# A change to a kernel

A Trainium2 kernel in raw Bass. Each change is traced through the code before it is run; then its result is given, and at the end why.

## The inputs

From the reference program:

~~~python
kernel_name = 'mk_gnn_resnorm_d4_gnn_r8_202e2d'
~~~

The reference program's inputs, by name, type and shape:

~~~text
x: float32 [256, 768]
src: int32 [4096]
dst: int32 [4096]
edge_type_3: int32 [4096]
L0_gnn_query_embs: float32 [8, 64, 768]
L0_gnn_W_rel1: float32 [3, 768, 768]
L0_gnn_W_root1: float32 [768, 768]
L0_gnn_b1: float32 [768]
L0_gnn_W_rel2: float32 [3, 768, 768]
L0_gnn_W_root2: float32 [768, 768]
L0_gnn_b2: float32 [768]
L0_gnn_Wg: float32 [768, 1536]
L0_gnn_bg: float32 [768]
L0_gnn_Wq: float32 [768, 1536]
L0_gnn_bq: float32 [768]
L1_gnn_W1: float32 [768, 768]
L1_gnn_b1: float32 [768]
L1_gnn_W2: float32 [768, 768]
L1_gnn_b2: float32 [768]
L2_gnn_W: float32 [768, 768]
L2_gnn_b: float32 [768]
L3_gnn_W1: float32 [3, 768, 768]
L3_gnn_q1: float32 [768, 4]
L3_gnn_k1: float32 [768, 4]
L3_gnn_b1: float32 [768]
L3_gnn_W2: float32 [3, 768, 768]
L3_gnn_q2: float32 [768, 1]
L3_gnn_k2: float32 [768, 1]
L3_gnn_b2: float32 [768]
~~~

## The kernel

This version passes the check below. Parts that the changes do not touch are left out, as marked.

~~~python
from contextlib import ExitStack
import concourse.bass as bass
from concourse import mybir
P = 128
N = 256
NM = N // P
F = 768
FC = F // P
FH = F // 2
E = 4096
EC = E // P
R = 3
B = 8
NB = N // B
L = 64
LH = 32
NJ = 4
JS = NB // NJ
STEPS = B * JS
HEADS = (4, 1)
BANKS = 8
RING_PRE = 3
RING_POST = 5
HOT = 4
ATT = 4
BIG = 1e30
EPS = 1e-5
EPS_Z = 1e-16
SLOPE = 0.2
ALU = mybir.AluOpType
ACT = mybir.ActivationFunctionType
AX = mybir.AxisListType
F32 = mybir.dt.float32
F32R = mybir.dt.float32r
F16 = mybir.dt.float16
BF16 = mybir.dt.bfloat16
I32 = mybir.dt.int32
WEIGHTS = (["WgT_q"] + [f"Wrel1_{r}" for r in range(R)] + ["Wroot1", "WgT_h", "WqT_h", "WqT_q"]
           + [f"Wrel2_{r}" for r in range(R)] + ["Wroot2", "WgT_h", "WqT_h", "WqT_q"]
           + ["gcn1", "gcn2"] + [f"W1T_{r}" for r in range(R)] + ["gcn3"] + [f"W2T_{r}" for r in range(R)]
           + [f"W1_{r}" for r in range(R)] + [f"W2_{r}" for r in range(R)])
PRE = 15
def weight_slot(i):
    return i % RING_PRE if i < PRE else (i - PRE) % RING_POST
def weight_before(i):
    for k in range(i - 1, -1, -1):
        if weight_slot(k) == weight_slot(i):
            return k
    return None
def weight_uses(i):
    return sum(weight_slot(k) == weight_slot(i) for k in range(i + 1))
def plan_tiles():
    t = [(("A", m, h), "AV"[h]) for m in range(NM) for h in range(2)]
    t += [(("qg", c, h), "V") for c in range(4) for h in range(2)]
    for g in range(2):
# ... lines 56 to 58 left out
        t += [(("Y", g, r, m, h), "AV"[h]) for r in range(R) for m in range(NM) for h in range(2)]
        t += [(("agg", g, c), "AV"[c % 2]) for c in range(FC)]
        t += [(("hg", g, m, h), "V") for m in range(NM) for h in range(2)]
        t += [(("alpha", g, c), "A") for c in range(FC)]
    t += [(("back", m, h), "V") for m in range(NM) for h in range(2)]
    t += [(("xT", 0, c), "AV"[c % 2]) for c in range(FC)]
    t += [(("Yg", 0, m, h), "AV"[h]) for m in range(NM) for h in range(2)]
    t += [(("agg", 2, c), "AV"[c % 2]) for c in range(FC)]
    t += [(("Yg", 1, m, h), "AV"[h]) for m in range(NM) for h in range(2)]
    t += [(("out", 0, m, h), "V") for m in range(NM) for h in range(2)]
    t += [(("wqk", 0), "A")]
    t += [(("xT", 1, c), "AV"[c % 2]) for c in range(FC)]
    t += [(("Yg", 2, m, h), "AV"[h]) for m in range(NM) for h in range(2)]
    t += [(("out", 1, m, h), "V") for m in range(NM) for h in range(2)]
    t += [(("wqk", 1), "A")]
    t += [(("xT", 2, c), "AV"[c % 2]) for c in range(FC)]
    for k in range(2):
        t += [(("QN", k), "A"), (("KT", k), "A")]
# ... lines 77 to 85 left out
TILES = plan_tiles()
NUMBER = {name: i for i, (name, _) in enumerate(TILES)}
DRAINS = {name: sum(e == TILES[i][1] for _, e in TILES[:i + 1]) for name, i in NUMBER.items()}
def build(nc, a, out):
    ctx = ExitStack()
    with ctx:
        def sem(name):
            return ctx.enter_context(nc.semaphore(name))
        def sb(name, shape, dt=F32, stack=ctx):
            return stack.enter_context(nc.sbuf_tensor(name, shape, dt))
        W = sb("weight_slots", [P, RING_PRE, FC, F])
        HA = sb("colsA", [P, FC, N])
        HB = sb("colsB", [P, FC, N])
        XT = sb("x_cols", [P, FC, N])
        QX = sb("qi_cols_or_x_rows", [P, NM * F])
        TY = sb("tanh_cols_or_y_rows", [P, NM * F])
        Y = sb("products", [P, NM, R, F])
        Acnt = sb("edge_counts", [P, NM, R, N])
        AnT = sb("mean_weights_T", [P, NM, R, N])
        AgT = sb("gcn_weights_T", [P, NM, N])
        ident = sb("ident", [P, P])
        sel = sb("gate_select", [P, JS, P], F32R)
        ones4 = sb("ones_per_node", [P, NJ])
        bcol = sb("bias_cols", [P, 5, FC])
        qk = [sb(f"qk{k}", [P, FC, 2 * HEADS[k]]) for k in range(2)]
        wqk = [sb(f"wqk{k}", [P, FC, R * 2 * HEADS[k]]) for k in range(2)]
        QN = sb("q_of_node", [P, NM, R * 2 * HEADS[0]])
        KT = sb("k_rows", [R * 2 * HEADS[0], N])
        idxf = sb("edge_floats", [P, 3, EC])
        comb = sb("edge_rel_src", [P, EC])
        cnt = sb("counts", [P, NM, 8])
# ... lines 117 to 120 left out
        early, late = ExitStack(), ExitStack()
        Mt = sb("gate_moving", [P, B, 2, F], F32R, early)
        qrep = sb("q_replicated", [P, 2, 2, F], F32, early)
        att = sb("gate_attention", [P, ATT, 2, F], F32, early)
        early.close()
        Wx = sb("weight_slots_late", [P, RING_POST - RING_PRE, FC, F], F32, late)
        U = sb("edge_scores", [P, NM, HEADS[0], R, N], F32, late)
        PT = sb("edge_weights_T", [P, NM, HEADS[0], R, N], F32, late)
        late.close()
        def flat(t):
            return t[:, :, :].rearrange("p c n -> p (c n)")
# ... lines 132 to 143 left out
        hg_hi = [Y[:, 0, m, :] for m in range(NM)]
        hg_lo = [Y[:, 1, m, :] for m in range(NM)]
        qiT = QX[:, :].rearrange("p (c n) -> p c n", c=FC)
# ... lines 147 to 149 left out
        yrows = TY[:, :].rearrange("p (m f) -> p m f", m=NM)
        brow = flat(XT).rearrange("p (m f) -> p m f", m=NM)
        xplus = [[Y[:, m, 2, :] for m in range(NM)]] * 2 + [
            [flat(HB)[:, m * F:(m + 1) * F] for m in range(NM)]]
        hide = AnT
        elu_m = U[:, 0, 0:2, :, :].rearrange("p h r n -> p (h r n)")
        Mt_graph = Mt[:, :, :, :].rearrange("p b h f -> p b (h f)")
        ps = ctx.enter_context(nc.psum_tensor("ps", [P, BANKS, 512], F32))
        gsum = [ps[:, 3 * i:3 * i + 3, :].rearrange("p b n -> p (b n)") for i in range(2)]
        gqi = [ps[:, 6 + i, 0:FC * NB].rearrange("p (c n) -> p c n", c=FC) for i in range(2)]
        def wslot(i):
            s = weight_slot(i)
            return W[:, s, :, :] if s < RING_PRE else Wx[:, s - RING_PRE, :, :]
        def psum(name, width, parts=P):
            return ps[0:parts, NUMBER[name] % BANKS, 0:width]
        tile_full = sem("tile_full")
        drained = {"A": sem("drained_by_act"), "V": sem("drained_by_dve")}
# ... lines 167 to 172 left out
        const_made = sem("const_made")
# ... lines 174 to 180 left out
        qg_hi_ready = sem("qg_hi_ready")
        qg_placed = sem("qg_placed")
        hg_hi_ready = sem("hg_hi_ready")
        hg_in = [sem(f"hg_in{b}") for b in range(B)]
        hg_placed = sem("hg_placed")
        qrep_in = [sem(f"qrep_in{u}") for u in range(2)]
        sum_ready = sem("sum_ready")
        sig_ready = sem("sig_ready")
        prod_ready = sem("prod_ready")
        prods_summed = sem("prods_summed")
        qi_copied = sem("qi_copied")
        tanh_ready = sem("tanh_ready")
        h_out = sem("h_out")
        dve_chain = sem("dve_chain")
# ... lines 195 to 207 left out
        def wait_drained(eng, *names):
            most = {}
            for name in names:
                e = TILES[NUMBER[name]][1]
                most[e] = max(most.get(e, 0), DRAINS[name])
            for e, n in most.items():
                eng.wait_ge(drained[e], n)
        def wait_full(eng, name):
            eng.wait_ge(tile_full, NUMBER[name] + 1)
        @block.sync
        def _(sp):
            for k, name in enumerate(("dst", "src", "etype")):
                sp.dma_start(idx[:, k, :], a[name].rearrange("(p c) -> p c", p=P)).then_inc(ints_in, 16)
            def load(i):
                before = weight_before(i)
                if before is not None:
                    sp.wait_ge(weights_used, before + 1)
                sp.dma_start(wslot(i), a[WEIGHTS[i]].rearrange("(c p) n -> p c n", p=P)).then_inc(
                    weight_in[weight_slot(i)], 16)
            qT_rows = a["qT"].rearrange("(c p) n -> p c n", p=P)
            for k in range(2):
                sp.dma_start(qT[k], qT_rows[:, 3 * k:3 * k + 3, :]).then_inc(q_in, 16)
            sp.dma_start(bg_row[:, :], a["bg"]).then_inc(small_in, 16)
            load(0)
            sp.dma_start(XT[:, :, :], a["xT"].rearrange("(c p) n -> p c n", p=P)).then_inc(x_in, 16)
            load(1)
            sp.dma_start(bcol[:, :, :], a["bias_cols"]).then_inc(small_in, 16)
            for k in range(2):
                sp.dma_start(qk[k][:, :, :], a[f"qk{k}"]).then_inc(small_in, 16)
            q_rows = a["q"].rearrange("(b h l) f -> b l h f", h=2, l=LH)
            def place_q(g, b, u):
                for n in range(NJ):
                    sp.dma_start(qrep[n * LH:(n + 1) * LH, u, :, :],
                                 q_rows[bass.ds(b, 1), :, :, :].rearrange("o l h f -> (o l) h f")).then_inc(
                        qrep_in[u], 16)
            for i in range(2, 9):
                load(i)
            for g in range(2):
                if g == 1:
                    for i in range(9, PRE + 1):
                        load(i)
                for u in range(2):
                    if g == 1:
                        sp.wait_ge(prod_ready, STEPS + JS * (u - 1))
                    place_q(g, u, u)
                with sp.Fori(1, B // 2) as i2:
                    for u in range(2):
                        sp.wait_ge(prod_ready, i2 * (2 * JS) + (STEPS * g + JS * (u - 1)))
                        place_q(g, i2 * 2 + u, u)
            for i in range(PRE + 1, len(WEIGHTS)):
                if i == PRE + RING_PRE:
                    sp.wait_ge(h_out, 2 * FC + 1)
                    for k in range(2):
                        sp.dma_start(brow[:, k, :], a[f"brow{k}"].partition_broadcast(P)).then_inc(brow_in, 16)
                load(i)
                if WEIGHTS[i] == "W2T_2":
                    sp.wait_ge(xplus_ready, 1)
                    sp.dma_start(brow[:, 0, :], a["brow2"].partition_broadcast(P)).then_inc(brow_in, 16)
            for m in range(NM):
                sp.wait_ge(x_ready, NM * 3 + m + 1)
                sp.dma_start(out[m * P:(m + 1) * P, :], xrows[:, m, :]).then_inc(out_done, 16)
            sp.wait_ge(out_done, 16 * NM)
        @block.gpsimd
        def _(pool):
            pool.iota(iota_i, [[1, F]], base=0, channel_multiplier=0).then_inc(iota_made, 1)
            pool.memset(ident[:, :], 0.0).then_inc(const_made, 1)
            pool.memset(ones4[:, :], 0.0).then_inc(const_made, 1)
            pool.wait_ge(const_made, 2)
            pool.affine_select(out=ident[:, :], in_=ident[:, :], compare_op=ALU.not_equal, fill=1.0, base=0,
                               pattern=[[-1, P]], channel_multiplier=1).then_inc(const_made, 1)
            for n in range(NJ):
                pool.wait_ge(const_made, 3 + n)
                pool.memset(ones4[n * LH:(n + 1) * LH, n:n + 1], 1.0).then_inc(const_made, 1)
            pool.wait_ge(const_made, 7)
            pool.memset(ones_row[:, :], 1.0).then_inc(const_made, 1)
            pool.wait_ge(const_made, 8)
            pool.memset(epsc[:, :], EPS).then_inc(const_made, 1)
            wait_drained(pool, ("qg", 3, 1))
            for part, rows in ((0, qg_hi), (1, qg_lo)):
                for b2 in range(2):
                    for h in range(2):
                        p0 = (2 * b2 + h) * LH
                        dst = Mt[part * LH:(part + 1) * LH, b2:B:2, h, :].bitcast(F32)
                        pool.dma_start(dst, rows[p0:p0 + LH, :, :]).then_inc(qg_placed, 16)
            pool.wait_ge(qg_placed, 16 * 8)
            pool.sem_inc(prods_summed, ATT)
            for g in range(2):
                for m in range(NM):
                    wait_drained(pool, ("hg", g, m, 1))
                    for q in range(B // NM):
                        b = m * (B // NM) + q
                        for part, rows in ((2, hg_hi), (3, hg_lo)):
                            for h in range(2):
                                pool.dma_start(Mt[part * LH:(part + 1) * LH, b, h, :].bitcast(F32),
                                               rows[m][q * NB:(q + 1) * NB, :]).then_inc(hg_in[b], 16)
                for b in range(B):
                    pool.wait_ge(hg_in[b], 64 * (g + 1))
                    pool.sem_inc(hg_placed, 1)
            for k in range(3):
                pool.wait_ge(x_ready, NM * (k + 1))
                pool.wait_ge(brow_in, 16 * (2 if k < 2 else 3))
                if k == 2:
                    wait_drained(pool, ("Yr", 0, R - 1, NM - 1, 1))
                for m in range(NM):
                    ins = pool.tensor_tensor(xplus[k][m], xrows[:, m, :], brow[:, k % 2, :], ALU.add)
                    if m == NM - 1:
                        ins.then_inc(xplus_ready, 1)
        @block.tensor
        def _(pe):
            weight = [0]
            def next_weight(name):
                i = weight[0]
                assert WEIGHTS[i] == name, (WEIGHTS[i], name)
                pe.wait_ge(weight_in[weight_slot(i)], 16 * weight_uses(i))
                weight[0] += 1
                return wslot(i)
            def acquire(name):
                i = NUMBER[name]
                if i >= BANKS:
                    wait_drained(pe, TILES[i - BANKS][0])
            def rows_half(name, cols, w, m, h, extra=None):
                acquire(name)
                if extra is not None:
                    pe.matmul(psum(name, FH), extra[0], extra[1], start=True, stop=False)
                for c in range(FC):
                    mm = pe.matmul(psum(name, FH), cols(c, m), w[:, c, h * FH:(h + 1) * FH],
                                   start=(c == 0 and extra is None), stop=(c == FC - 1))
                mm.then_inc(tile_full, 1)
                return mm
            def cols_chunk(name, c, pairs):
                acquire(name)
                for k, (w, x) in enumerate(pairs):
                    mm = pe.matmul(psum(name, N), w[:, c * P:(c + 1) * P], x,
                                   start=(k == 0), stop=(k == len(pairs) - 1))
                mm.then_inc(tile_full, 1)
            def used():
                pe.drain().then_inc(weights_used, 1)
            def of(t):
                return lambda c, m: t[:, c, m * P:(m + 1) * P]
            def edge_chunk(c, u, first, last):
                pe.wait_ge(hot_ready, c + 1)
                for m in range(NM):
                    for h in range(2):
                        mm = pe.matmul(psum(("A", m, h), FH), hot[u][:, F + m * P:F + (m + 1) * P],
                                       hot[u][:, h * FH:(h + 1) * FH], start=first, stop=last,
                                       skip_group_check=True)
                mm.then_inc(hot_used, 1)
                return mm
# ... lines 356 to 388 left out
            for g in range(2):
# ... lines 390 to 409 left out
                    for h in range(2):
                        rows_half(("hg", g, m, h), of(HA), w, m, h)
                used()
                def gate_sum(b, j, t, k):
                    if j == 0:
                        pe.wait_ge(hg_placed, b + (B * g + 1))
                    pe.wait_ge(sig_ready, t - 1)
                    for n in range(3):
                        mm = pe.matmul(gsum[k % 2][:, n * 512:(n + 1) * 512], sel[:, j, :],
                                       Mt_graph[:, bass.ds(b, 1), n * 512:(n + 1) * 512], start=True, stop=True)
                    mm.then_inc(sum_ready, 1)
                def gate_reduce(b, u, j, t, k):
                    if j == 0:
                        pe.wait_ge(qi_copied, b + B * g)
                    pe.wait_ge(prod_ready, t + 1)
                    for c in range(FC):
                        for h in range(2):
                            mm = pe.matmul(gqi[u][:, c, j * NJ:(j + 1) * NJ],
                                           att[:, k % ATT, h, c * P:(c + 1) * P], ones4[:, :],
                                           start=(h == 0), stop=(h == 1))
                    mm.then_inc(prods_summed, 1)
                def gate_pair(i2, last):
                    for k in range(2 * JS):
                        if not (last and k == 2 * JS - 1):
                            k1 = k + 1
                            gate_sum(i2 * 2 + k1 // JS, k1 % JS, i2 * (2 * JS) + (STEPS * g + k1), k1)
                        gate_reduce(i2 * 2 + k // JS, k // JS, k % JS, i2 * (2 * JS) + (STEPS * g + k), k)
                wait_drained(pe, ("hg", g, NM - 1, 1))
                pe.wait_ge(sel_made, 4)
                if g == 0:
                    pe.wait_ge(qg_placed, 16 * 8)
                pe.wait_ge(hg_placed, B * g + 1)
                for n in range(3):
                    mm = pe.matmul(gsum[0][:, n * 512:(n + 1) * 512], sel[:, 0, :],
                                   Mt_graph[:, 0, n * 512:(n + 1) * 512], start=True, stop=True)
                mm.then_inc(sum_ready, 1)
                with pe.Fori(0, B // 2 - 1) as i2:
                    gate_pair(i2, False)
                gate_pair(B // 2 - 1, True)
                wh = next_weight("WqT_h")
                wq = next_weight("WqT_q")
                pe.wait_ge(qi_copied, B * (g + 1) + 1)
                for c in range(FC):
                    cols_chunk(("alpha", g, c), c, [(wh[:, k, :], HA[:, k, :]) for k in range(FC)]
                               + [(wq[:, k, :], qiT[:, k, :]) for k in range(FC)])
# ... lines 455 to 464 left out
            def x_to_cols(k):
                pe.wait_ge(x_ready, NM * (k + 1))
                for c in range(FC):
                    acquire(("xT", k, c))
                    for m in range(NM):
                        mm = pe.transpose(psum(("xT", k, c), N)[:, m * P:(m + 1) * P],
                                          xrows[:, m, c * P:(c + 1) * P], ident[:, :])
                    mm.then_inc(tile_full, 1)
                wait_drained(pe, ("xT", k, FC - 1), ("xT", k, FC - 2))
            def gcn_product(k, name, x):
                w = next_weight(name)
                for m in range(NM):
                    for h in range(2):
                        rows_half(("Yg", k, m, h), of(x), w, m, h)
                used()
                wait_drained(pe, ("Yg", k, 1, 0), ("Yg", k, 1, 1))
            def gcn_rows(k, slot):
                for m in range(NM):
                    for h in range(2):
                        acquire(("out", k, m, h))
                        for s in range(NM):
                            mm = pe.matmul(psum(("out", k, m, h), FH), AgT[:, s, m * P:(m + 1) * P],
                                           Y[:, s, slot, h * FH:(h + 1) * FH], start=(s == 0), stop=(s == NM - 1))
                        mm.then_inc(tile_full, 1)
            def qk_weights(k):
                C = 2 * HEADS[k]
                acquire(("wqk", k))
                for r in range(R):
                    w = next_weight(f"W{k + 1}T_{r}")
                    for c in range(FC):
                        o = c * R * C + r * C
                        for f in range(FC):
                            mm = pe.matmul(psum(("wqk", k), 512)[:, o:o + C], w[:, f, c * P:(c + 1) * P],
                                           qk[k][:, f, :], start=(f == 0), stop=(f == FC - 1))
                    if r == R - 1:
                        mm.then_inc(tile_full, 1)
                    used()
            x_to_cols(0)
            gcn_product(0, "gcn1", HB)
            wait_drained(pe, ("AgT", 1))
            for c in range(FC):
                cols_chunk(("agg", 2, c), c, [(Y[:, s, 0, :], AgT[:, s, :]) for s in range(NM)])
            wait_drained(pe, ("agg", 2, FC - 1), ("agg", 2, FC - 2))
            gcn_product(1, "gcn2", HA)
            gcn_rows(0, 1)
            qk_weights(0)
            x_to_cols(1)
            gcn_product(2, "gcn3", HB)
            gcn_rows(1, 0)
            qk_weights(1)
            x_to_cols(2)
            for k in range(2):
                H, C = HEADS[k], 2 * HEADS[k]
                x = (HB, HA)[k]
                if k == 1:
                    pe.wait_ge(h_out, 2 * FC + 2)
                wait_drained(pe, ("wqk", k))
                acquire(("QN", k))
                for m in range(NM):
# ... lines 524 to 559 left out
                for m in range(NM):
                    for h in range(2):
                        name = ("att", m, h) if k == 0 else ("out", 2, m, h)
                        acquire(name)
                        D = F // H if k == 0 else FH
# ... lines 565 to 582 left out
        def _(act):
            def drain_copy(name, dst, src):
                wait_full(act, name)
                act.activation(dst, src, ACT.Copy).then_inc(drained["A"], 1)
# ... lines 587 to 595 left out
            for g in range(2):
# ... lines 597 to 609 left out
                for m in range(NM):
                    for h in range(2):
                        wait_full(act, ("hg", g, m, h))
                        act.activation(hg_hi[m][:, h * FH:(h + 1) * FH].bitcast(F32R), psum(("hg", g, m, h), FH),
                                       ACT.Copy).then_inc(hg_hi_ready, 1)
                with act.Fori(0, B // 2) as i2:
                    for k in range(2 * JS):
                        act.wait_ge(sum_ready, i2 * (2 * JS) + (STEPS * g + k + 1))
                        act.wait_ge(prods_summed, i2 * (2 * JS) + (STEPS * g + k + 1))
                        act.activation(att[:, k % ATT, :, :].rearrange("p h f -> p (h f)"), gsum[k % 2],
                                       ACT.Sigmoid).then_inc(sig_ready, 1)
                act.wait_ge(qi_copied, B * (g + 1) + 1)
                act.activation(TY[:, :], QX[:, :], ACT.Tanh).then_inc(tanh_ready, 1)
                for c in range(FC):
                    wait_full(act, ("alpha", g, c))
                    act.activation(alpha[:, c, :], psum(("alpha", g, c), N), ACT.Sigmoid,
                                   bias=bcol[:, 2, c:c + 1]).then_inc(drained["A"], 1)
            def layer_norm_std(k):
                for m in range(NM):
                    act.wait_ge(var_ready, NM * k + m + 1)
                    act.activation(mv[:, m, 2:3], mv[:, m, 1:2], ACT.Sqrt, bias=epsc[:, :]).then_inc(std_ready, 1)
            def drain_x(k):
                for c in range(0, FC, 2):
                    drain_copy(("xT", k, c), HB[:, c, :], psum(("xT", k, c), N))
            def drain_gcn(k, slot):
                for m in range(NM):
                    drain_copy(("Yg", k, m, 0), Y[:, m, slot, 0:FH], psum(("Yg", k, m, 0), FH))
            act.wait_ge(const_made, 9)
            layer_norm_std(0)
            drain_x(0)
# ... lines 640 to 643 left out
                               bias=bcol[:, 3, c:c + 1]).then_inc(drained["A"], 1)
            drain_gcn(1, 1)
            layer_norm_std(1)
            drain_copy(("wqk", 0), wqk[0][:, :, :].rearrange("p c n -> p (c n)"), psum(("wqk", 0), FC * R * 2 * HEADS[0]))
            drain_x(1)
            drain_gcn(2, 0)
            layer_norm_std(2)
            drain_copy(("wqk", 1), wqk[1][:, :, :].rearrange("p c n -> p (c n)"), psum(("wqk", 1), FC * R * 2 * HEADS[1]))
            drain_x(2)
            for k in range(2):
                H, C = HEADS[k], 2 * HEADS[k]
                drain_copy(("QN", k), QN[:, :, 0:R * C], psum(("QN", k), NM * R * C).rearrange("p (m c) -> p m c", m=NM))
                drain_copy(("KT", k), KT[0:R * C, :], psum(("KT", k), N, R * C))
                wait_drained(act, ("KT", k))
                for i in range((H * R + 1) // 2):
                    wait_full(act, ("Kb", k, i))
# ... lines 660 to 665 left out
                def exps(m):
                    act.wait_ge(nmax_ready, NM * k + m + 1)
                    for h in range(H):
                        v = U[:, m, h, :, :].rearrange("p r n -> p (r n)")
                        act.activation(v, v, ACT.Exp, bias=smx[:, m, 1, h:h + 1]).then_inc(e_ready, 1)
# ... lines 671 to 689 left out
        def _(dve):
            links = [0]
            def link(ins):
                links[0] += 1
                ins.then_inc(dve_chain, 1)
                dve.wait_ge(dve_chain, links[0])
            def drain_copy(name, dst, src):
                wait_full(dve, name)
                dve.tensor_copy(dst, src).then_inc(drained["V"], 1)
            dve.sem_inc(qi_copied, 1)
            dve.wait_ge(ints_in, 48)
            dve.wait_ge(iota_made, 1)
            dve.tensor_copy(iota_h, iota_i)
# ... lines 703 to 705 left out
            def one_hots(c, u, wait):
                if wait:
                    dve.wait_ge(hot_used, c - (HOT - 1))
                dve.tensor_scalar(hot[u][:, 0:F], iota_h, comb[:, bass.ds(c, 1)], None, ALU.is_equal)
                dve.tensor_scalar(hot[u][:, F:F + N], iota_h[:, 0:N], idxf[:, 0, bass.ds(c, 1)], None,
                                  ALU.is_equal).then_inc(hot_ready, 1)
# ... lines 712 to 754 left out
            for g in range(2):
# ... lines 756 to 774 left out
                        f = slice(h * FH, (h + 1) * FH)
                        dve.tensor_tensor(hg_lo[m][:, f].bitcast(F32R), psum(("hg", g, m, h), FH), hg_hi[m][:, f],
                                          ALU.subtract).then_inc(drained["V"], 1)
                def copy_qi(b, u, t):
                    dve.wait_ge(prods_summed, t + (ATT + 1))
                    dve.tensor_copy(qiT[:, :, bass.ds(b * NB, NB)], gqi[u]).then_inc(qi_copied, 1)
                def products(i2, first):
                    for k in range(2 * JS):
                        u = k // JS
                        if k % JS == 0:
                            dve.wait_ge(qrep_in[u], i2 * (16 * NJ) + 16 * NJ * (B // 2 * g + 1))
                        dve.wait_ge(sig_ready, i2 * (2 * JS) + (STEPS * g + k + 1))
                        v = att[:, k % ATT, :, :]
                        dve.tensor_tensor(v, v, qrep[:, u, :, :], ALU.mult).then_inc(prod_ready, 1)
                        if k % JS == 1 and not (first and u == 0):
                            copy_qi(i2 * 2 + (u - 1), 1 - u, i2 * (2 * JS) + (STEPS * g + JS * u - 1))
                products(0, True)
                with dve.Fori(1, B // 2) as i2:
                    products(i2, False)
                copy_qi(B - 1, 1, STEPS * (g + 1) - 1)
                dve.wait_ge(tanh_ready, g + 1)
                link(dve.tensor_tensor(thT, thT, HA[:, :, :], ALU.subtract))
                for c in range(FC):
                    wait_drained(dve, ("alpha", g, c))
                    link(dve.tensor_tensor(alpha[:, c, :], alpha[:, c, :], thT[:, c, :], ALU.mult))
                    dve.tensor_tensor(HB[:, c, :], alpha[:, c, :], HA[:, c, :], ALU.add).then_inc(h_out, 1)
            dve.wait_ge(h_out, 2 * FC)
            dve.tensor_tensor(HA[:, :, :], HB[:, :, :], XT[:, :, :], ALU.add).then_inc(h_out, 1)
            def layer_norm(k, source, drains):
                for m in range(NM):
# ... lines 805 to 822 left out
            def y_half(m, h):
                return yrows[:, m, h * FH:(h + 1) * FH]
            def drain_x(k):
                for c in range(1, FC, 2):
                    drain_copy(("xT", k, c), HB[:, c, :], psum(("xT", k, c), N))
            def drain_gcn(k, slot):
                for m in range(NM):
                    drain_copy(("Yg", k, m, 1), Y[:, m, slot, FH:F], psum(("Yg", k, m, 1), FH))
            def residual(k):
                dve.wait_ge(xplus_ready, k + 1)
                for m in range(NM):
                    for h in range(2):
                        wait_full(dve, ("out", k, m, h))
                        dve.tensor_tensor(y_half(m, h), psum(("out", k, m, h), FH), xplus[k][m][:, h * FH:(h + 1) * FH],
                                          ALU.add).then_inc(drained["V"], 1)
                wait_drained(dve, ("out", k, 1, 1))
# ... lines 839 to 854 left out
            for k in range(2):
                H, C = HEADS[k], 2 * HEADS[k]
# ... lines 857 to 880 left out
                if k == 0:
                    D = F // H
# ... lines 883 to 909 left out
def kernel(**inputs):
# ... lines 911 to 914 left out
    def cols(w):
        return np.ascontiguousarray(np.transpose(w))
    def chunks(v):
        return np.ascontiguousarray(np.swapaxes(v.reshape(FC, P, -1), 0, 1))
# ... lines 919 to 940 left out
    a = {k: nc.dram_tensor(f"in_{k}", x.shape, mb.dt.from_np(x.dtype), kind="ExternalInput").ap()
         for k, x in arrays.items()}
    out = nc.dram_tensor("out_x", (N, F), mb.dt.float32, kind="ExternalOutput").ap()
# ... lines 944 to 947 left out
~~~

## The check

Each version is built for the chip and then run in the instruction-level simulator with its race detector on. The run must end, and the outputs must be finite and agree with the reference within bounds. A version can fail by a data race, a semaphore race, a deadlock, NaN or inf, wrong values, a read of memory that it has not written, or a refusal by the build. The simulator fills memory that was never written with NaN and refuses most reads of bytes that still belong to an earlier tile. The race detector takes semaphore waits and drains, with what follows from them, as order. Queue order serves between TensorE's matmuls and transposes, except in the row-tile case below; on another engine it does not order a compute instruction's write after an earlier compute instruction's read, whatever the distance. It also counts as data races, when nothing orders them, two engines on one PSUM bank and 32-partition quadrant, reads included; two matmuls from different row tiles of one tiling mode into one bank and quadrant; and two Pool instructions in which different Q7 cores both read or both write the same 16 partitions, the cores being counted from each operand's start partition. A wait on an engine's compute instruction covers its earlier compute instructions. Most reads of SBUF or PSUM bytes last written under another tensor's name are refused, padding included.

## Change 1, to the kernel above

~~~diff
--- before.py
+++ after.py
@@ -23,6 +23,9 @@
 RING_POST = 5
 HOT = 4
 ATT = 4
+LAG = 3
+CHUNKS = (slice(0, 512), slice(512, 2 * F))
+REDS = STEPS + LAG
 BIG = 1e30
 EPS = 1e-5
 EPS_Z = 1e-16
@@ -35,11 +38,15 @@
 F16 = mybir.dt.float16
 BF16 = mybir.dt.bfloat16
 I32 = mybir.dt.int32
-WEIGHTS = (["WgT_q"] + [f"Wrel1_{r}" for r in range(R)] + ["Wroot1", "WgT_h", "WqT_h", "WqT_q"]
-           + [f"Wrel2_{r}" for r in range(R)] + ["Wroot2", "WgT_h", "WqT_h", "WqT_q"]
-           + ["gcn1", "gcn2"] + [f"W1T_{r}" for r in range(R)] + ["gcn3"] + [f"W2T_{r}" for r in range(R)]
-           + [f"W1_{r}" for r in range(R)] + [f"W2_{r}" for r in range(R)])
-PRE = 15
+WEIGHTS = ["WgT_q"]
+GATE_AT = []
+for _g in range(2):
+    WEIGHTS += [f"Wrel{_g + 1}_{_r}" for _r in range(R)] + [f"Wroot{_g + 1}", "WgT_h"]
+    WEIGHTS += [f"W{_g + 1}T_{_r}" for _r in range(R)]
+    GATE_AT.append(len(WEIGHTS))
+    WEIGHTS += ["WqT_h", "WqT_q"]
+PRE = len(WEIGHTS)
+WEIGHTS += ["gcn1", "gcn2", "gcn3"] + [f"W1_{_r}" for _r in range(R)] + [f"W2_{_r}" for _r in range(R)]
 def weight_slot(i):
     return i % RING_PRE if i < PRE else (i - PRE) % RING_POST
 def weight_before(i):
@@ -59,6 +66,8 @@
         t += [(("Y", g, r, m, h), "AV"[h]) for r in range(R) for m in range(NM) for h in range(2)]
         t += [(("agg", g, c), "AV"[c % 2]) for c in range(FC)]
         t += [(("hg", g, m, h), "V") for m in range(NM) for h in range(2)]
+        t += [(("wqk", g), "A")]
+        t += [(("qiT", g, c), "AV"[c % 2]) for c in range(FC)]
         t += [(("alpha", g, c), "A") for c in range(FC)]
     t += [(("back", m, h), "V") for m in range(NM) for h in range(2)]
     t += [(("xT", 0, c), "AV"[c % 2]) for c in range(FC)]
@@ -66,11 +75,9 @@
     t += [(("agg", 2, c), "AV"[c % 2]) for c in range(FC)]
     t += [(("Yg", 1, m, h), "AV"[h]) for m in range(NM) for h in range(2)]
     t += [(("out", 0, m, h), "V") for m in range(NM) for h in range(2)]
-    t += [(("wqk", 0), "A")]
     t += [(("xT", 1, c), "AV"[c % 2]) for c in range(FC)]
     t += [(("Yg", 2, m, h), "AV"[h]) for m in range(NM) for h in range(2)]
     t += [(("out", 1, m, h), "V") for m in range(NM) for h in range(2)]
-    t += [(("wqk", 1), "A")]
     t += [(("xT", 2, c), "AV"[c % 2]) for c in range(FC)]
     for k in range(2):
         t += [(("QN", k), "A"), (("KT", k), "A")]
@@ -105,12 +112,12 @@
         AgT = sb("gcn_weights_T", [P, NM, N])
         ident = sb("ident", [P, P])
         sel = sb("gate_select", [P, JS, P], F32R)
-        ones4 = sb("ones_per_node", [P, NJ])
+        window = sb("ones_window", [P, 2 * P])
         bcol = sb("bias_cols", [P, 5, FC])
         qk = [sb(f"qk{k}", [P, FC, 2 * HEADS[k]]) for k in range(2)]
         wqk = [sb(f"wqk{k}", [P, FC, R * 2 * HEADS[k]]) for k in range(2)]
         QN = sb("q_of_node", [P, NM, R * 2 * HEADS[0]])
-        KT = sb("k_rows", [R * 2 * HEADS[0], N])
+        KT = window[0:R * 2 * HEADS[0], :]
         idxf = sb("edge_floats", [P, 3, EC])
         comb = sb("edge_rel_src", [P, EC])
         cnt = sb("counts", [P, NM, 8])
@@ -121,7 +128,7 @@
         early, late = ExitStack(), ExitStack()
         Mt = sb("gate_moving", [P, B, 2, F], F32R, early)
         qrep = sb("q_replicated", [P, 2, 2, F], F32, early)
-        att = sb("gate_attention", [P, ATT, 2, F], F32, early)
+        att = sb("gate_products", [P, ATT, 2, F], F32, early)
         early.close()
         Wx = sb("weight_slots_late", [P, RING_POST - RING_PRE, FC, F], F32, late)
         U = sb("edge_scores", [P, NM, HEADS[0], R, N], F32, late)
@@ -153,10 +160,12 @@
             [flat(HB)[:, m * F:(m + 1) * F] for m in range(NM)]]
         hide = AnT
         elu_m = U[:, 0, 0:2, :, :].rearrange("p h r n -> p (h r n)")
+        att_flat = [att[:, i, :, :].rearrange("p h f -> p (h f)") for i in range(ATT)]
+        qrep_flat = [qrep[:, u, :, :].rearrange("p h f -> p (h f)") for u in range(2)]
         Mt_graph = Mt[:, :, :, :].rearrange("p b h f -> p b (h f)")
         ps = ctx.enter_context(nc.psum_tensor("ps", [P, BANKS, 512], F32))
         gsum = [ps[:, 3 * i:3 * i + 3, :].rearrange("p b n -> p (b n)") for i in range(2)]
-        gqi = [ps[:, 6 + i, 0:FC * NB].rearrange("p (c n) -> p c n", c=FC) for i in range(2)]
+        gqi = [ps[:, 6 + h, 0:FH] for h in range(2)]
         def wslot(i):
             s = weight_slot(i)
             return W[:, s, :, :] if s < RING_PRE else Wx[:, s - RING_PRE, :, :]
@@ -181,14 +190,15 @@
         qg_hi_ready = sem("qg_hi_ready")
         qg_placed = sem("qg_placed")
         hg_hi_ready = sem("hg_hi_ready")
-        hg_in = [sem(f"hg_in{b}") for b in range(B)]
+        hg_in = [[sem(f"hg_{part}_in{b}") for b in range(B)] for part in ("hi", "lo")]
         hg_placed = sem("hg_placed")
         qrep_in = [sem(f"qrep_in{u}") for u in range(2)]
         sum_ready = sem("sum_ready")
         sig_ready = sem("sig_ready")
         prod_ready = sem("prod_ready")
+        halves_added = sem("halves_added")
         prods_summed = sem("prods_summed")
-        qi_copied = sem("qi_copied")
+        qi_rows = sem("qi_rows")
         tanh_ready = sem("tanh_ready")
         h_out = sem("h_out")
         dve_chain = sem("dve_chain")
@@ -214,6 +224,12 @@
                 eng.wait_ge(drained[e], n)
         def wait_full(eng, name):
             eng.wait_ge(tile_full, NUMBER[name] + 1)
+        def place_hg(queue, m, part):
+            rows = (hg_hi, hg_lo)[part][m]
+            for q in range(B // NM):
+                b = m * (B // NM) + q
+                queue.dma_start(Mt[(2 + part) * LH:(3 + part) * LH, b, :, :].bitcast(F32),
+                                rows[q * NB:(q + 1) * NB, :].unsqueeze(1).broadcast_to([NB, 2, F])).then_inc(hg_in[part][b], 16)
         @block.sync
         def _(sp):
             for k, name in enumerate(("dst", "src", "etype")):
@@ -240,27 +256,32 @@
                     sp.dma_start(qrep[n * LH:(n + 1) * LH, u, :, :],
                                  q_rows[bass.ds(b, 1), :, :, :].rearrange("o l h f -> (o l) h f")).then_inc(
                         qrep_in[u], 16)
-            for i in range(2, 9):
-                load(i)
+            at = 2
             for g in range(2):
-                if g == 1:
-                    for i in range(9, PRE + 1):
-                        load(i)
                 for u in range(2):
                     if g == 1:
-                        sp.wait_ge(prod_ready, STEPS + JS * (u - 1))
+                        sp.wait_ge(prod_ready, 4 + 2 * (STEPS + JS * (u - 1)))
                     place_q(g, u, u)
+                while at < GATE_AT[g]:
+                    load(at)
+                    at += 1
+                for m in range(NM):
+                    wait_drained(sp, ("hg", g, m, 1))
+                    place_hg(sp, m, 0)
+                while weight_before(at) < GATE_AT[g]:
+                    load(at)
+                    at += 1
                 with sp.Fori(1, B // 2) as i2:
                     for u in range(2):
-                        sp.wait_ge(prod_ready, i2 * (2 * JS) + (STEPS * g + JS * (u - 1)))
+                        sp.wait_ge(prod_ready, i2 * (4 * JS) + (4 + 2 * (STEPS * g + JS * (u - 1))))
                         place_q(g, i2 * 2 + u, u)
-            for i in range(PRE + 1, len(WEIGHTS)):
+            for i in range(at, len(WEIGHTS)):
                 if i == PRE + RING_PRE:
                     sp.wait_ge(h_out, 2 * FC + 1)
                     for k in range(2):
                         sp.dma_start(brow[:, k, :], a[f"brow{k}"].partition_broadcast(P)).then_inc(brow_in, 16)
                 load(i)
-                if WEIGHTS[i] == "W2T_2":
+                if WEIGHTS[i] == "W1_0":
                     sp.wait_ge(xplus_ready, 1)
                     sp.dma_start(brow[:, 0, :], a["brow2"].partition_broadcast(P)).then_inc(brow_in, 16)
             for m in range(NM):
@@ -271,13 +292,13 @@
         def _(pool):
             pool.iota(iota_i, [[1, F]], base=0, channel_multiplier=0).then_inc(iota_made, 1)
             pool.memset(ident[:, :], 0.0).then_inc(const_made, 1)
-            pool.memset(ones4[:, :], 0.0).then_inc(const_made, 1)
+            pool.memset(window[:, :], 0.0).then_inc(const_made, 1)
             pool.wait_ge(const_made, 2)
             pool.affine_select(out=ident[:, :], in_=ident[:, :], compare_op=ALU.not_equal, fill=1.0, base=0,
                                pattern=[[-1, P]], channel_multiplier=1).then_inc(const_made, 1)
             for n in range(NJ):
                 pool.wait_ge(const_made, 3 + n)
-                pool.memset(ones4[n * LH:(n + 1) * LH, n:n + 1], 1.0).then_inc(const_made, 1)
+                pool.memset(window[n * LH:(n + 1) * LH, P - NJ + n:P - NJ + n + 1], 1.0).then_inc(const_made, 1)
             pool.wait_ge(const_made, 7)
             pool.memset(ones_row[:, :], 1.0).then_inc(const_made, 1)
             pool.wait_ge(const_made, 8)
@@ -289,20 +310,20 @@
                         p0 = (2 * b2 + h) * LH
                         dst = Mt[part * LH:(part + 1) * LH, b2:B:2, h, :].bitcast(F32)
                         pool.dma_start(dst, rows[p0:p0 + LH, :, :]).then_inc(qg_placed, 16)
-            pool.wait_ge(qg_placed, 16 * 8)
-            pool.sem_inc(prods_summed, ATT)
+            pool.sem_inc(halves_added, LAG)
             for g in range(2):
                 for m in range(NM):
                     wait_drained(pool, ("hg", g, m, 1))
-                    for q in range(B // NM):
-                        b = m * (B // NM) + q
-                        for part, rows in ((2, hg_hi), (3, hg_lo)):
-                            for h in range(2):
-                                pool.dma_start(Mt[part * LH:(part + 1) * LH, b, h, :].bitcast(F32),
-                                               rows[m][q * NB:(q + 1) * NB, :]).then_inc(hg_in[b], 16)
+                    place_hg(pool, m, 1)
                 for b in range(B):
-                    pool.wait_ge(hg_in[b], 64 * (g + 1))
+                    for part in range(2):
+                        pool.wait_ge(hg_in[part][b], 16 * (g + 1))
                     pool.sem_inc(hg_placed, 1)
+                with pool.Fori(0, STEPS // ATT) as i:
+                    for k in range(ATT):
+                        pool.wait_ge(prod_ready, i * (2 * ATT) + (4 + 2 * (STEPS * g + k + 1)))
+                        pool.tensor_tensor(att[:, k, 0, :], att[:, k, 0, :], att[:, k, 1, :], ALU.add).then_inc(
+                            halves_added, 1)
             for k in range(3):
                 pool.wait_ge(x_ready, NM * (k + 1))
                 pool.wait_ge(brow_in, 16 * (2 if k < 2 else 3))
@@ -344,6 +365,19 @@
                 pe.drain().then_inc(weights_used, 1)
             def of(t):
                 return lambda c, m: t[:, c, m * P:(m + 1) * P]
+            def qk_weights(k):
+                C = 2 * HEADS[k]
+                acquire(("wqk", k))
+                for r in range(R):
+                    w = next_weight(f"W{k + 1}T_{r}")
+                    for c in range(FC):
+                        o = c * R * C + r * C
+                        for f in range(FC):
+                            mm = pe.matmul(psum(("wqk", k), 512)[:, o:o + C], w[:, f, c * P:(c + 1) * P],
+                                           qk[k][:, f, :], start=(f == 0), stop=(f == FC - 1))
+                    if r == R - 1:
+                        mm.then_inc(tile_full, 1)
+                    used()
             def edge_chunk(c, u, first, last):
                 pe.wait_ge(hot_ready, c + 1)
                 for m in range(NM):
@@ -410,45 +444,47 @@
                     for h in range(2):
                         rows_half(("hg", g, m, h), of(HA), w, m, h)
                 used()
-                def gate_sum(b, j, t, k):
-                    if j == 0:
-                        pe.wait_ge(hg_placed, b + (B * g + 1))
-                    pe.wait_ge(sig_ready, t - 1)
+                qk_weights(g)
+                def gate_sum(i, k):
+                    if k % JS == 0:
+                        pe.wait_ge(hg_placed, i * (B // NM) + (B * g + k // JS + 1))
                     for n in range(3):
-                        mm = pe.matmul(gsum[k % 2][:, n * 512:(n + 1) * 512], sel[:, j, :],
-                                       Mt_graph[:, bass.ds(b, 1), n * 512:(n + 1) * 512], start=True, stop=True)
-                    mm.then_inc(sum_ready, 1)
-                def gate_reduce(b, u, j, t, k):
-                    if j == 0:
-                        pe.wait_ge(qi_copied, b + B * g)
-                    pe.wait_ge(prod_ready, t + 1)
-                    for c in range(FC):
-                        for h in range(2):
-                            mm = pe.matmul(gqi[u][:, c, j * NJ:(j + 1) * NJ],
-                                           att[:, k % ATT, h, c * P:(c + 1) * P], ones4[:, :],
-                                           start=(h == 0), stop=(h == 1))
+                        if n < 2:
+                            pe.wait_ge(prod_ready, i * STEPS + (2 * (STEPS * g + k) + 1 + n))
+                        mm = pe.matmul(gsum[k % 2][:, n * 512:(n + 1) * 512], sel[:, k % JS, :],
+                                       Mt_graph[:, bass.ds(i * (B // NM) + k // JS, 1), n * 512:(n + 1) * 512],
+                                       start=True, stop=True)
+                        if n != 1:
+                            mm.then_inc(sum_ready, 1)
+                def gate_reduce(k, added):
+                    pe.wait_ge(halves_added, added)
+                    z = P - NJ - k * NJ
+                    for h in range(2):
+                        mm = pe.matmul(gqi[h], window[:, z:z + P], att[:, k % ATT, 0, h * FH:(h + 1) * FH],
+                                       start=(k == 0), stop=(k == STEPS // NM - 1), skip_group_check=True)
                     mm.then_inc(prods_summed, 1)
-                def gate_pair(i2, last):
-                    for k in range(2 * JS):
-                        if not (last and k == 2 * JS - 1):
-                            k1 = k + 1
-                            gate_sum(i2 * 2 + k1 // JS, k1 % JS, i2 * (2 * JS) + (STEPS * g + k1), k1)
-                        gate_reduce(i2 * 2 + k // JS, k // JS, k % JS, i2 * (2 * JS) + (STEPS * g + k), k)
-                wait_drained(pe, ("hg", g, NM - 1, 1))
+                wait_drained(pe, ("hg", g, NM - 1, 1), ("wqk", g))
                 pe.wait_ge(sel_made, 4)
                 if g == 0:
                     pe.wait_ge(qg_placed, 16 * 8)
-                pe.wait_ge(hg_placed, B * g + 1)
-                for n in range(3):
-                    mm = pe.matmul(gsum[0][:, n * 512:(n + 1) * 512], sel[:, 0, :],
-                                   Mt_graph[:, 0, n * 512:(n + 1) * 512], start=True, stop=True)
-                mm.then_inc(sum_ready, 1)
-                with pe.Fori(0, B // 2 - 1) as i2:
-                    gate_pair(i2, False)
-                gate_pair(B // 2 - 1, True)
+                with pe.Fori(0, NM) as i:
+                    for k in range(STEPS // NM):
+                        gate_sum(i, k)
+                        if k == LAG:
+                            pe.wait_ge(qi_rows, i + NM * g)
+                        gate_reduce((k - LAG) % (STEPS // NM), i * (STEPS // NM) + (STEPS * g + k + 1))
+                for k in range(STEPS // NM - LAG, STEPS // NM):
+                    gate_reduce(k, STEPS * g + STEPS // NM + k + 1 + LAG)
+                pe.wait_ge(qi_rows, NM * (g + 1))
+                for c in range(FC):
+                    acquire(("qiT", g, c))
+                    for m in range(NM):
+                        mm = pe.transpose(psum(("qiT", g, c), N)[:, m * P:(m + 1) * P],
+                                          yrows[:, m, c * P:(c + 1) * P], ident[:, :])
+                    mm.then_inc(tile_full, 1)
                 wh = next_weight("WqT_h")
                 wq = next_weight("WqT_q")
-                pe.wait_ge(qi_copied, B * (g + 1) + 1)
+                wait_drained(pe, ("qiT", g, FC - 2), ("qiT", g, FC - 1))
                 for c in range(FC):
                     cols_chunk(("alpha", g, c), c, [(wh[:, k, :], HA[:, k, :]) for k in range(FC)]
                                + [(wq[:, k, :], qiT[:, k, :]) for k in range(FC)])
@@ -486,19 +522,6 @@
                             mm = pe.matmul(psum(("out", k, m, h), FH), AgT[:, s, m * P:(m + 1) * P],
                                            Y[:, s, slot, h * FH:(h + 1) * FH], start=(s == 0), stop=(s == NM - 1))
                         mm.then_inc(tile_full, 1)
-            def qk_weights(k):
-                C = 2 * HEADS[k]
-                acquire(("wqk", k))
-                for r in range(R):
-                    w = next_weight(f"W{k + 1}T_{r}")
-                    for c in range(FC):
-                        o = c * R * C + r * C
-                        for f in range(FC):
-                            mm = pe.matmul(psum(("wqk", k), 512)[:, o:o + C], w[:, f, c * P:(c + 1) * P],
-                                           qk[k][:, f, :], start=(f == 0), stop=(f == FC - 1))
-                    if r == R - 1:
-                        mm.then_inc(tile_full, 1)
-                    used()
             x_to_cols(0)
             gcn_product(0, "gcn1", HB)
             wait_drained(pe, ("AgT", 1))
@@ -507,11 +530,9 @@
             wait_drained(pe, ("agg", 2, FC - 1), ("agg", 2, FC - 2))
             gcn_product(1, "gcn2", HA)
             gcn_rows(0, 1)
-            qk_weights(0)
             x_to_cols(1)
             gcn_product(2, "gcn3", HB)
             gcn_rows(1, 0)
-            qk_weights(1)
             x_to_cols(2)
             for k in range(2):
                 H, C = HEADS[k], 2 * HEADS[k]
@@ -612,13 +633,28 @@
                         wait_full(act, ("hg", g, m, h))
                         act.activation(hg_hi[m][:, h * FH:(h + 1) * FH].bitcast(F32R), psum(("hg", g, m, h), FH),
                                        ACT.Copy).then_inc(hg_hi_ready, 1)
-                with act.Fori(0, B // 2) as i2:
-                    for k in range(2 * JS):
-                        act.wait_ge(sum_ready, i2 * (2 * JS) + (STEPS * g + k + 1))
-                        act.wait_ge(prods_summed, i2 * (2 * JS) + (STEPS * g + k + 1))
-                        act.activation(att[:, k % ATT, :, :].rearrange("p h f -> p (h f)"), gsum[k % 2],
-                                       ACT.Sigmoid).then_inc(sig_ready, 1)
-                act.wait_ge(qi_copied, B * (g + 1) + 1)
+                drain_copy(("wqk", g), wqk[g][:, :, :].rearrange("p c n -> p (c n)"),
+                           psum(("wqk", g), FC * R * 2 * HEADS[g]))
+                def sigmoids(first, end):
+                    with act.Fori(first // 2, end // 2) as i:
+                        for k in range(2):
+                            for n in range(2):
+                                act.wait_ge(sum_ready, i * 4 + (2 * STEPS * g + 2 * k + n + 1))
+                                v = gsum[k][:, CHUNKS[n]]
+                                act.activation(v, v, ACT.Sigmoid).then_inc(sig_ready, 1)
+                def drain_qi(m):
+                    act.wait_ge(prods_summed, REDS * g + LAG + STEPS // NM * (m + 1))
+                    for h in range(2):
+                        ins = act.activation(yrows[:, m, h * FH:(h + 1) * FH], gqi[h], ACT.Copy)
+                    ins.then_inc(qi_rows, 1)
+                half = STEPS // NM + 2 * LAG
+                sigmoids(0, half)
+                drain_qi(0)
+                sigmoids(half, STEPS)
+                drain_qi(1)
+                for c in range(0, FC, 2):
+                    drain_copy(("qiT", g, c), qiT[:, c, :], psum(("qiT", g, c), N))
+                wait_drained(act, ("qiT", g, FC - 2), ("qiT", g, FC - 1))
                 act.activation(TY[:, :], QX[:, :], ACT.Tanh).then_inc(tanh_ready, 1)
                 for c in range(FC):
                     wait_full(act, ("alpha", g, c))
@@ -644,11 +680,9 @@
                                bias=bcol[:, 3, c:c + 1]).then_inc(drained["A"], 1)
             drain_gcn(1, 1)
             layer_norm_std(1)
-            drain_copy(("wqk", 0), wqk[0][:, :, :].rearrange("p c n -> p (c n)"), psum(("wqk", 0), FC * R * 2 * HEADS[0]))
             drain_x(1)
             drain_gcn(2, 0)
             layer_norm_std(2)
-            drain_copy(("wqk", 1), wqk[1][:, :, :].rearrange("p c n -> p (c n)"), psum(("wqk", 1), FC * R * 2 * HEADS[1]))
             drain_x(2)
             for k in range(2):
                 H, C = HEADS[k], 2 * HEADS[k]
@@ -696,7 +730,7 @@
             def drain_copy(name, dst, src):
                 wait_full(dve, name)
                 dve.tensor_copy(dst, src).then_inc(drained["V"], 1)
-            dve.sem_inc(qi_copied, 1)
+            dve.sem_inc(prod_ready, 4)
             dve.wait_ge(ints_in, 48)
             dve.wait_ge(iota_made, 1)
             dve.tensor_copy(iota_h, iota_i)
@@ -775,23 +809,18 @@
                         f = slice(h * FH, (h + 1) * FH)
                         dve.tensor_tensor(hg_lo[m][:, f].bitcast(F32R), psum(("hg", g, m, h), FH), hg_hi[m][:, f],
                                           ALU.subtract).then_inc(drained["V"], 1)
-                def copy_qi(b, u, t):
-                    dve.wait_ge(prods_summed, t + (ATT + 1))
-                    dve.tensor_copy(qiT[:, :, bass.ds(b * NB, NB)], gqi[u]).then_inc(qi_copied, 1)
-                def products(i2, first):
+                with dve.Fori(0, B // 2) as i2:
                     for k in range(2 * JS):
                         u = k // JS
                         if k % JS == 0:
                             dve.wait_ge(qrep_in[u], i2 * (16 * NJ) + 16 * NJ * (B // 2 * g + 1))
-                        dve.wait_ge(sig_ready, i2 * (2 * JS) + (STEPS * g + k + 1))
-                        v = att[:, k % ATT, :, :]
-                        dve.tensor_tensor(v, v, qrep[:, u, :, :], ALU.mult).then_inc(prod_ready, 1)
-                        if k % JS == 1 and not (first and u == 0):
-                            copy_qi(i2 * 2 + (u - 1), 1 - u, i2 * (2 * JS) + (STEPS * g + JS * u - 1))
-                products(0, True)
-                with dve.Fori(1, B // 2) as i2:
-                    products(i2, False)
-                copy_qi(B - 1, 1, STEPS * (g + 1) - 1)
+                        dve.wait_ge(prods_summed, i2 * (2 * JS) + (REDS * g + k))
+                        for n in range(2):
+                            dve.wait_ge(sig_ready, i2 * (4 * JS) + (2 * (STEPS * g + k) + n + 1))
+                            dve.tensor_tensor(att_flat[k % ATT][:, CHUNKS[n]], gsum[k % 2][:, CHUNKS[n]],
+                                              qrep_flat[u][:, CHUNKS[n]], ALU.mult).then_inc(prod_ready, 1)
+                for c in range(1, FC, 2):
+                    drain_copy(("qiT", g, c), qiT[:, c, :], psum(("qiT", g, c), N))
                 dve.wait_ge(tanh_ready, g + 1)
                 link(dve.tensor_tensor(thT, thT, HA[:, :, :], ALU.subtract))
                 for c in range(FC):
~~~

### Trace

1. The diff, hunk by hunk.
   - Constants: LAG=3, CHUNKS (columns 0-511 and 512-1535), REDS=67.
   - WEIGHTS: W1T and W2T move ahead of each gate, GATE_AT=[9,19], PRE=21.
   - plan_tiles: "wqk" moves before the gate, and "qiT" tiles are added.
   - SBUF: `window` replaces `ones4`, and KT becomes a view of it.
   - Views: att_flat and qrep_flat are new; gqi is now banks 6 and 7, 384 columns each.
   - Semaphores: hg_in is split in two, and halves_added and qi_rows are new.
   - SP: place_q comes earlier, SP places the hi rows, and the load schedule changes.
   - Pool: window memsets, lo-row placement, half adds.
   - PE: qk_weights moves, gate_sum and gate_reduce are rewritten, qiT transposes are added.
   - ACT: sigmoid in place in PSUM, drain_qi, qiT drains.
   - DVE: prod_ready is seeded with 4, products go PSUM to att, odd qiT chunks are drained.

2. Space. `ones4` (16 B) and KT (1024 B) leave and `window` (1024 B) enters, a net change of -16 B. Nothing grows. KT is 24 rows of window, and ACT writes it only after a tile_full that PE raises behind its last window read.

3. Weight ring. GATE_AT[0]=9. At `at`=9, 10, 11 weight_before gives 6, 7, 8, all below 9; at 12 it gives 9 and the loop stops. The wait for load(11) is weights_used>=9, met by W1T_2's `used()` ahead of the gate. For g=1, 19, 20 and 21 have 16, 17 and 18 before them, and 22 has 19, so the comparison never meets None. Weights 24 and 25 are first users of the late slots, and SP waits for h_out 13 before them. Consistent.

4. Could SP starve PE before the gate? load(8) needs weights_used>=6, which is WgT_h's `used()` after the hg rows. SP then waits on hg drains by DVE. No wait there depends on the gate, so that part advances.

5. place_q for g=0 now precedes load(2). Formerly it followed load(8), hence the hg matmuls. Does qrep carry a setup view in those bytes? The view definitions are left out, so this stays open.

6. Placement of hg. Destination `Mt[..., b, :, :]` is [32,2,768], and the source is broadcast to [32,2,768]. Repeated source reads are legal for a DMA. Each hg_in[part][b] gets 16 per g and Pool waits for 16*(g+1) on both parts before hg_placed rises. PE needs 4i+8g+k//8+1, at most 8(g+1). Matches.

7. First reductions. At i=0, k=0, 1, 2 PE calls gate_reduce(29), (30), (31), reading att slots 1, 2, 3 before any product. Are those bytes ever written? The qg rows have shape [128,4,768] twice, 24576 B, exactly att's size. Formerly the seed of prods_summed that let ACT write att waited on qg_placed, which suggests that the qg rows are views of att. That definition is unseen, so it is only likely. The result itself is discarded, since gate_reduce(0) has start=True, which overwrites.

8. att reuse. The DVE product of step t waits for prods_summed >= 67g+t. Step 1 writes slot 1 after reduction number 1 (slot 1). Step 4 writes slot 0 after the fourth reduction, the one with k=0. Closed by that count. Pool's add waits for 4+2(t+1), so both chunks exist. PE waits for halves_added>=t+1 against a seed of 3, so the reduction issued at t covers step t-3. Aligned.

9. gsum reuse. At step t PE waits for prod_ready>=2t+1 before bank 0, and >=2t+2 before banks 1 and 2 (with the k%2 offset of 3). With the seed of 4, the chunk-0 product of step t-2 is number 2t+1 and chunk 1 is 2t+2. ACT on one chunk and DVE on the other use different banks. DVE takes one PSUM operand and one SBUF operand, and Pool touches only SBUF. Legal and ordered.

10. The bank 6/7 handoff at mid-gate, with numbers for g=0. PE in outer trip i=1 runs:
   - k=0: gate_sum step 32, reduce(29)
   - k=1: gate_sum step 33, reduce(30)
   - k=2: gate_sum step 34, reduce(31), so prods_summed=35
   - k=3: gate_sum step 35, then `if k == LAG: pe.wait_ge(qi_rows, i + NM * g)`, which is qi_rows>=1.

   Each step raises sum_ready twice (n=0 and n=2), so 36 steps leave it at 72.

11. Who raises qi_rows? Only ACT's drain_qi. It stands after `sigmoids(0, half)` with `half = STEPS // NM + 2 * LAG` = 32+6 = 38. That loop is Fori(0,19) with two steps per trip, steps 0 to 37. Trip i=17 takes steps 34 and 35, and its last wait is 4*17+2+1+1=72, which is met. Trip i=18, k=0, n=0 waits for 72+1=73.

12. Can 73 come from elsewhere? sum_ready is incremented only by gate_sum in the printed code, and step 36 is PE's i=1, k=4, queued behind the qi_rows wait. Is that wait perhaps already satisfied by a seed? DVE seeds prod_ready and Pool seeds halves_added; no printed line seeds qi_rows. For g=0, i=0 the threshold is 0 and passes, so the first real test is here. PE waits for ACT's drain_qi(0), and ACT waits for PE's step 36. The cycle is closed: a handoff at k=3 allows ACT at most 36 steps before the drain, and the code asks for 38.

13. The others cannot break it. DVE finishes step 35's products. prods_summed is 35, enough for step 35, and step 36 needs more sigmoids. Pool finishes its adds, and SP waits on prod_ready for a later block. Everything stops.

14. Remaining places. After the gate the final reductions need halves_added up to 64g+67, covering all products. The qiT transposes wait for qi_rows 2(g+1), and Tanh waits for both qiT drain streams. These look sound but are not reached. The qk operands' small_in wait lies in left-out PE lines.

15. Weighing. The qrep and att aliases (steps 5 and 7) are only possible faults on unseen lines. The PE/ACT cycle of steps 10 to 12 follows from printed lines on every schedule, in the first gate. The forecast is a run that never ends: ACT stuck on sum_ready>=73, PE on qi_rows>=1.

Verdict before the run: it deadlocks (chance of passing: 3 in 100).

### Result

The version deadlocked.

~~~text
DeadlockException: Deadlock detected!
simulate(): machine quiescent with 7 timeline(s) still parked — deadlock:
  Core 0: PE waits for ACT, ACT waits for PE.
  The program has branches, so an instruction said to be still to come may never run.
  Core 0: PE is stuck at I-979 (RegisterAlu, just before kernel.py:463): qi_rows (Sem148) is 0 and must be >= 1. ACT I-3291 (Activation, kernel.py:648) would add 1, but comes 10 instructions after I-3274, where ACT is stuck; 3 more instructions would add to it.
  Core 0: ACT is stuck at I-3274 (Activation, kernel.py:644): sum_ready (Sem143) is 72 and must be >= 73. PE I-915 (Matmult, kernel.py:454) adds 1 on each pass of its loop, and PE is stuck in that loop at I-979; 127 more instructions would add to it.
  Core 0: DVE is stuck at I-3868 (RegisterAlu, just before kernel.py:820): prods_summed (Sem147) is 35 and must be >= 36. PE I-939 (Matmult, kernel.py:463) adds 1 on each pass of its loop, and PE is stuck in that loop at I-979; 69 more instructions would add to it.
  Core 0: PL is stuck at I-310 (TensorTensor, kernel.py:325): prod_ready (Sem145) is 76 and must be >= 78. DVE I-3826 (TensorTensor, kernel.py:820) adds 1 on each pass of its loop, and DVE is stuck in that loop at I-3868; 63 more instructions would add to it.
  Core 0: SP is stuck at I-4565 (FusedRegOps, just before kernel.py:256): prod_ready (Sem145) is 76 and must be >= 84. DVE I-3826 (TensorTensor, kernel.py:820) adds 1 on each pass of its loop, and DVE is stuck in that loop at I-3868; 63 more instructions would add to it.
~~~

## Trying a fix

Step 12 found it: PE at I-979 needs `qi_rows` 1, which ACT's `drain_qi(0)` raises, while ACT at I-3274 needs `sum_ready` 73 first. The changed `half` of 38 steps must become 36, the even bound that `k == LAG` permits.

~~~diff
--- before.py
+++ after.py
@@ -648,5 +648,5 @@
                         ins = act.activation(yrows[:, m, h * FH:(h + 1) * FH], gqi[h], ACT.Copy)
                     ins.then_inc(qi_rows, 1)
-                half = STEPS // NM + 2 * LAG
+                half = STEPS // NM + LAG + 1
                 sigmoids(0, half)
                 drain_qi(0)
~~~

ACT then stops at `sum_ready` 72, finds `prods_summed` 35 reachable without the handoff, and raises `qi_rows`. Both sigmoid loops keep whole pairs, trips 0 to 17 and 18 to 31, so the totals hold in both gates. No space changes. The remaining risk is a hidden fault in left-out views: `qrep` is filled earlier, and the discarded first reductions read `att` bytes likely written as qg rows. Chance of passing: 84 in 100.

The patched version passed the check.

The run confirms the handoff count and shows no fault behind it in the simulator; the patched version was not run on a chip. The patch cures the fault and gives up no reachable overlap or part of the change. "must become 36" is too strong: by the printed waits 34 would also end, while 32 would not, since step 34's sum waits for `prod_ready` 69. The forecast's alias doubt guessed at left-out lines.

## Why change 1 failed

The deciding rule comes from the code: each engine runs its own instructions in order, and each wait's only supplier stands behind the other. Before the change two `gqi` buffers alternated and `copy_qi` followed the second product of the next block, whose sums PE could issue before it needed that copy. A chip would be harmed too: the Trainium skill's hang-debugging page lists unsatisfiable semaphore waits as a cause of hangs.

The trace in hindsight. The verdict was right, and steps 10 to 12 decided it. Recounted, 36 steps of 2 increments give 72, and 72 products on a seed of 4 give the printed `prod_ready` of 76. Steps 5 and 7 rested on left-out view definitions, and the `small_in` remark in step 14 on left-out PE lines. The patched version keeps the `place_q` order and the early reductions and passed, so under this checker those doubts are settled.

To carry over. When a loop is software-pipelined with a lag and a buffer is handed over in the middle, count how many steps the producer can issue before its handover wait, and compare that with how many steps the consumer demands before it releases the buffer: here 36 against 38.
